# A change to a kernel

A Trainium2 kernel in raw Bass. Each change is traced through the code before it is run; then its result is given, and at the end why.

## The inputs

From the reference program:

~~~python
kernel_name = 'mk_gnn_ffn_d2_gnn_r32_1cc710'
~~~

The reference program's inputs, by name, type and shape:

~~~text
x: float32 [3125, 256]
src: int32 [50000]
dst: int32 [50000]
edge_weight: float32 [50000]
L0_gnn_weight: float32 [256, 256]
L0_gnn_bias: float32 [256]
L0_ffn_W_gat: float32 [256, 16]
L0_ffn_att_src: float32 [4, 4]
L0_ffn_att_dst: float32 [4, 4]
L0_ffn_b_gat: float32 [16]
L0_ffn_ln_gamma: float32 [16]
L0_ffn_ln_beta: float32 [16]
L0_ffn_W1: float32 [4, 256, 512]
L0_ffn_b1: float32 [4, 512]
L0_ffn_W2: float32 [4, 512, 256]
L0_ffn_b2: float32 [4, 256]
L0_ffn_edge_index: int32 [2, 32768]
L1_gnn_W1: float32 [256, 256]
L1_gnn_as1: float32 [4, 64]
L1_gnn_ad1: float32 [4, 64]
L1_gnn_b1: float32 [256]
L1_gnn_W2: float32 [256, 256]
L1_gnn_as2: float32 [4, 64]
L1_gnn_ad2: float32 [4, 64]
L1_gnn_b2: float32 [256]
L1_gnn_WN: float32 [256, 256]
L1_gnn_asN: float32 [4, 64]
L1_gnn_adN: float32 [4, 64]
L1_gnn_bN: float32 [256]
L1_ffn_Wr: float32 [256, 8]
L1_ffn_br: float32 [8]
L1_ffn_W1: float32 [8, 256, 512]
L1_ffn_b1: float32 [8, 512]
L1_ffn_W2: float32 [8, 512, 256]
L1_ffn_b2: float32 [8, 256]
L1_ffn_gamma: float32 [256]
L1_ffn_beta: float32 [256]
~~~

## The kernel

This version passes the check below. Parts that the changes do not touch are left out, as marked.

~~~python
from contextlib import ExitStack
import concourse.bass as bass
from concourse import mybir
P = 128
N = 3125
D = 256
E = 50000
EG = 32768
NT = (N + P - 1) // P
LAST = N - (NT - 1) * P
F = 512
WORK = 17476
PERM = 5
ALONE = 5
COPIES = 4
GN = 5
HEADS = 4
QD = 4
GROUP = 24
DB = 32
STEP = 2.0 ** 50
NS = 4 * NT
# ... lines 23 to 30 left out
AX = mybir.AxisListType
# ... lines 32 to 34 left out
I32 = mybir.dt.int32
# ... lines 36 to 43 left out
        self.eng, self.sem, self.n, self.base, self.i, self.per = eng, sem, 0, 0, None, 0
    def enter(self, i, per):
        self.i, self.per, self.base, self.n = i, per, self.base + self.n, 0
    def leave(self, trips):
        assert self.n == self.per, (self.n, self.per)
        self.i, self.base, self.n = None, self.base + self.per * trips, 0
    def next(self, ins):
        ins.then_inc(self.sem, 1)
        self.n += 1
        at = self.base + self.n
        self.eng.wait_ge(self.sem, at if self.i is None else self.i * self.per + at)
def setup(nc, block, m, x_in):
    made, zeroed, iotas = m.sem("const_made"), m.sem("x_zeroed"), m.sem("iota_made")
    steps, prefixed = m.sem("setup_steps"), m.sem("setup_prefixed")
# ... lines 58 to 90 left out
    def _(sp):
        sp.dma_start(m.x[:, 0:NT - 1, :], x_in[0:(NT - 1) * P, :].rearrange("(t p) d -> p t d", p=P)).then_inc(m.x_loaded, 16)
        sp.wait_ge(zeroed, 1)
        sp.dma_start(m.x[0:LAST, NT - 1, :], x_in[(NT - 1) * P:N, :]).then_inc(m.x_loaded, 16)
# ... lines 95 to 100 left out
    ps_before, ps_total, ps_own = m.psum[0][:, 0:NT], m.psum[0][:, 64:64 + NT], m.psum[0][:, 128:128 + NT]
    pe.wait_ge(keyed, 1)
    for k, at, n in blocks:
        ins = nc.tensor.transpose(m.psum[1][0:n, k * P:(k + 1) * P], hi[:, at:at + n], m.ident[:, :])
    ins.then_inc(turned, 1)
    for g in range(groups):
        hots = m.rank_hot[g % 2]
# ... lines 108 to 126 left out
    width = len(blocks) * P
    keys = m.rank_keys[:, 0:width]
    ps_before, ps_total, ps_own = m.psum[0][:, 0:NT], m.psum[0][:, 64:64 + NT], m.psum[0][:, 128:128 + NT]
    total, add, total_i = small
    def mark(g, b):
        ins = nc.vector.tensor_scalar(m.rank_hot[g % 2][:, b, 0:width], keys, float(g * NT + b), None, ALU.is_equal)
# ... lines 133 to 136 left out
    for k, at, n in blocks:
        ins = nc.vector.tensor_copy(keys[0:n, k * P:(k + 1) * P], m.psum[1][0:n, k * P:(k + 1) * P])
    chain.next(ins)
    for slot in slots:
        ins = nc.vector.memset(slot, 0.0)
# ... lines 142 to 144 left out
        at = slice(g * NT, (g + 1) * NT)
# ... lines 146 to 174 left out
    loaded, cleared, rec_filled = (m.sem(f"{name}_{s}") for s in ("loaded", "cleared", "recfilled"))
    steps, spans, spanned, passed, brought = (m.sem(f"{name}_{s}") for s in ("steps", "spans", "spanned", "passed", "brought"))
    keyed, turned, hot, owned, ends, sums, counted, taken = (
        m.sem(f"{name}_{s}") for s in ("keyed", "turned", "hot", "owned", "ends", "sums", "counted", "taken"))
    key, hi, val = m.sort_key[:, 0:fc], m.sort_hi[:, 0:fc], m.sort_val[:, 0:fc]
    w, lo_i, place = m.sort_w[:, 0:fc], m.sort_lo[:, 0:fc], m.sort_place[:, 0:fc]
    small = m.sort_small
    own, total, nchunk, cend, add = (small[:, k, 0:NT] for k in range(5))
    total_i = m.sort_small_i[:, :]
    slots = m.sort_hi2[:, 0:fc], m.sort_row_f[:, 0:fc]
    span, ps_span = m.fine_span, m.psum[1][:, 0:P]
    past, ps_bucket = m.work[0:NT, 0:ncol], m.psum[2][:, 0:ncol]
# ... lines 187 to 192 left out
        for to, part in ((val, val_in), (w, w_in)):
# ... lines 194 to 199 left out
    def _(dve):
        nc.vector.memset(key, NT * P).then_inc(cleared, 1)
        nc.vector.memset(val, 0)
        nc.vector.memset(w, 0.0).then_inc(cleared, 1)
        nc.vector.memset(m.empty, 0.0).then_inc(cleared, 1)
    setup(nc, block, m, x_in)
    @block.sync
    def _(sp):
        sp.wait_ge(rec_filled, 16 * COPIES)
    @block.tensor
    def _(pe):
        rank_on_tensor(nc, pe, m, fc, 1, keyed, turned, hot, owned, ends, sums, counted, taken, hi, own)
        pe.wait_ge(spans, 1)
        nc.tensor.transpose(ps_span, span[:, 0, :], m.ident[:, :]).then_inc(spanned, 1)
        pe.wait_ge(passed, 1)
        nc.tensor.matmul(ps_bucket, m.ones[0:NT, :], past, start=True, stop=True).then_inc(counted, 1)
    @block.vector
    def _(dve):
        chain = Chain(dve, steps)
# ... lines 219 to 248 left out
        self.loaded, self.cleared = m.sem(f"{name}_loaded"), m.sem(f"{name}_cleared")
# ... lines 250 to 256 left out
    def load(self, sp):
        pf, rest = self.edges // self.fc, self.edges % self.fc
        sp.wait_ge(self.cleared, 1)
        for to, part in self.parts:
            sp.dma_start(to[0:pf, :], part[0:pf * self.fc].rearrange("(p f) -> p f", f=self.fc)).then_inc(self.loaded, 16)
            if rest:
                sp.dma_start(to[pf:pf + 1, 0:rest], part[pf * self.fc:self.edges].rearrange("(p f) -> p f", f=rest)).then_inc(self.loaded, 16)
# ... lines 264 to 267 left out
    steps, spans, spanned, hots, summed = (m.sem(f"{name}_{s}") for s in ("steps", "spans", "spanned", "hots", "summed"))
    keyed, turned_in, hot, owned, ends, sums, counted, taken = (
        m.sem(f"{name}_{s}") for s in ("keyed", "turnedin", "hot", "owned", "ends", "sums", "counted", "taken"))
    key, hi, val = keys.key, m.sort_hi[:, 0:fc], keys.val
    lo_i, place, slot = m.sort_lo[:, 0:fc], m.sort_place[:, 0:fc], m.sort_w[:, 0:fc]
    row, valid = m.sort_row[:, 0:fc], m.sort_hi2[:, 0:fc]
    small = m.fine_small
    own, nchunk, cend = small[:, 0, :], small[:, 1, :], small[:, 2, :]
    total, add = (small[:, 3 + k, 0:NT] for k in range(2))
    total_i = m.fine_small_i[:, 0:NT]
    slots = slot, m.sort_row_f[:, 0:fc]
    span, ps_span = m.fine_span, m.psum[1][:, 0:2 * P].rearrange("p (k n) -> p k n", k=2)
    turned = m.fine_turned[0:NS, :]
# ... lines 281 to 293 left out
        chain = Chain(dve, steps)
# ... lines 295 to 335 left out
    built, scaled, moved, steps = (m.sem(f"{name}_{s}") for s in ("built", "scaled", "moved", "steps"))
    ps = [m.psum[k][:, 0:NCS] for k in range(3)]
    ring = m.turned_ring
    RS = len(ring)
# ... lines 340 to 349 left out
    def _(act):
        for f in range(TURNED):
            s = ring[f % RS]
            act.wait_ge(built, f + 1)
            nc.scalar.activation(s.row[:, 0, :], s.raw, ACT.Copy, scale=m.turned_high[:, f:f + 1])
            nc.scalar.activation(s.row[:, 1, :], s.raw, ACT.Copy, scale=m.turned_low[:, f:f + 1])
            nc.scalar.activation(s.wide_row, s.raw, ACT.Copy, scale=record[:, f, 2:3]).then_inc(scaled, 1)
    @block.tensor
    def _(pe):
        for f in range(TURNED):
            s = ring[f % RS]
            pe.wait_ge(scaled, f + 1)
            for k in range(2):
                nc.tensor.matmul(ps[k], s.row[:, k, :], s.col, start=f == 0, stop=f == TURNED - 1)
            nc.tensor.matmul(ps[2], s.wide_row, s.wide_col, start=f == 0, stop=f == TURNED - 1).then_inc(moved, 1)
    def unpack(dve):
        chain = Chain(dve, steps)
# ... lines 367 to 381 left out
    col_hot = [m.perm_col[s][:, 0:ncol] for s in range(PERM)]
    row_hot = m.perm_row
# ... lines 384 to 398 left out
    def _(act):
        for f in range(fc):
            if scaled_by_act(f):
                s = f % PERM
                act.wait_ge(built, f + 1)
                nc.scalar.activation(row_hot[s][:, 0, :], m.perm_raw[s], ACT.Copy, scale=high[:, f:f + 1])
                nc.scalar.activation(row_hot[s][:, 1, :], m.perm_raw[s], ACT.Copy, scale=low[:, f:f + 1]).then_inc(scaled, 1)
# ... lines 406 to 432 left out
    steps, back = m.sem(f"{name}_steps"), m.sem(f"{name}_back")
    parts = m.work[:, 0:COPIES * 3 * ncol].rearrange("p (k c) -> p k c", k=COPIES)
    @block.sync
    def _(sp):
        sp.wait_ge(ranked, 1)
        for k in range(COPIES):
            sp.wait_ge(m.scatter_sent[k], 16 * ((columns_for(edges) - TURNED) // COPIES))
            sp.dma_start(parts[:, k, :], rec_dram[k][0:P * ncol, :].rearrange("(p c) k -> p (c k)", p=P)).then_inc(back, 16)
    @block.vector
    def _(dve):
        chain = Chain(dve, steps)
# ... lines 444 to 454 left out
        self.summed, self.squared, self.filled, self.steps, self.done = (
            m.sem(f"{name}_{s}") for s in ("summed", "squared", "filled", "steps", "done"))
        self.mean, self.var, self.std = (m.stats[:, k, 0:NT] for k in range(3))
        self.m, self.src, self.dst = m, src, dst
    def sums(self, nc, chain, g):
        at = slice(g * GN, (g + 1) * GN)
        chain.next(nc.vector.tensor_reduce(self.mean[:, at], self.src[:, at, :], AX.X, ALU.add))
        nc.vector.tensor_scalar(self.mean[:, at], self.mean[:, at], -1.0 / D, None, ALU.mult).then_inc(self.summed, 1)
    def squares(self, nc, act, g):
        at = slice(g * GN, (g + 1) * GN)
# ... lines 465 to 471 left out
    def scale(self, nc, dve, chain, g):
        at = slice(g * GN, (g + 1) * GN)
        dve.wait_ge(self.squared, g + 1)
        chain.next(nc.vector.reciprocal(self.std[:, at], self.std[:, at]))
        for t in range(g * GN, (g + 1) * GN):
            ins = nc.vector.tensor_scalar(self.dst[:, t, :], self.src[:, t, :], self.mean[:, t:t + 1], self.std[:, t:t + 1], ALU.add, ALU.mult)
        ins.then_inc(self.done, 1)
def norm_rows(nc, block, m, norm, loaded=None):
# ... lines 480 to 482 left out
        chain = Chain(dve, norm.steps)
# ... lines 484 to 492 left out
    def _(act):
        for g in range(groups):
            norm.squares(nc, act, g)
class Weights:
    def __init__(self, m, name, w_in, src_in, dst_in, bias_in):
        self.m, self.ins = m, (w_in, src_in, dst_in, bias_in)
        self.loaded, self.steps = m.sem(f"{name}_loaded"), m.sem(f"{name}_steps")
    def load(self, sp):
        m = self.m
        w_in, src_in, dst_in, bias_in = self.ins
        sp.dma_start(m.next_w[:, :, 0:D], w_in.rearrange("(k p) n -> p k n", p=P)).then_inc(self.loaded, 16)
        sp.dma_start(m.att[:, 0, :], src_in.rearrange("h c -> (h c)").partition_broadcast(P)).then_inc(self.loaded, 16)
        sp.dma_start(m.att[:, 1, :], dst_in.rearrange("h c -> (h c)").partition_broadcast(P)).then_inc(self.loaded, 16)
        sp.dma_start(m.next_bias, bias_in.partition_broadcast(P)).then_inc(self.loaded, 16)
    def fold(self, nc, dve):
        m = self.m
        chain = Chain(dve, self.steps)
        dve.wait_ge(self.loaded, 64)
        for k in range(2):
# ... lines 512 to 518 stand in the diff
    w1 = dh + 1 if att else dh
    hw = HEADS * w1
    rw = hw + HEADS if att else width
    loaded, turned, copied, made, taken, stored, steps = (
        m.sem(f"{name}_{s}") for s in ("loaded", "turned", "copied", "made", "taken", "stored", "steps"))
# ... lines 524 to 526 left out
    if prior is not None:
        scaled, moved, placed, after = (m.sem(f"{name}_{s}") for s in ("scaled", "moved", "placed", "settled"))
    if norm is not None:
        after = norm.done
    sums = m.acc[:, :, :].rearrange("p t d -> p (t d)")[:, 0:NS * (dh + 1)].rearrange("p (s w) -> p s w", s=NS)
# ... lines 532 to 535 left out
    TB = 3
    ps_t = [m.psum[j][:, 0:2 * P].rearrange("p (k n) -> p k n", k=2) for j in range(TB)]
    n_w = width + 2 * HEADS if att else width
    ps_h = [m.psum[TB + j][:, 0:n_w] for j in range(TB)]
# ... lines 540 to 542 left out
    rows = m.acc
    xt = m.slot_xt
# ... lines 545 to 548 left out
    def _(sp):
        if not early:
            sp.dma_start(wt[:, :, 0:width], w_in.rearrange("(k p) n -> p k n", p=P)).then_inc(loaded, 16)
        if att and not early:
            sp.dma_start(m.att[:, 0, 0:width], att_src.rearrange("h c -> (h c)").partition_broadcast(P)).then_inc(loaded, 16)
            sp.dma_start(m.att[:, 1, 0:width], att_dst.rearrange("h c -> (h c)").partition_broadcast(P)).then_inc(loaded, 16)
# ... lines 555 to 560 stand in the diff
        if att:
            sp.wait_ge(at_taken, (NT + 3) // 4)
            sp.dma_start(at_dram[:, :], m.at_rows[0:2 * HEADS, :]).then_inc(stored, 16)
            n_stored += 1
        sp.wait_ge(stored, 16 * n_stored)
# ... lines 566 to 638 left out
        def _(pool):
            for g in range(NT // GN):
                pool.wait_ge(scaled, g + 1)
                for out, part in places(g)[:POOLED]:
                    ins = nc.gpsimd.tensor_copy(out, part)
                ins.then_inc(moved, 1)
    @block.vector
    def _(dve):
        chain = Chain(dve, steps)
# ... lines 648 to 707 left out
def sum_edges(nc, block, m, name, table, rec, index, bucket, bias_in, graphs):
    hot, summed, taken, biased, built, scaled, moved, steps, loaded, unpacked = (
        m.sem(f"{name}_{s}") for s in ("hot", "summed", "taken", "biased", "built", "scaled", "moved", "steps", "loaded", "unpacked"))
    own = columns_for(EG)
    fc = LATER + own
    row_hot = m.perm_row
# ... lines 714 to 719 left out
        n, per = fc, ready - behind - 1 - between
        return max(0, min(n, max(min(c * n // per, LATER), (c - between) * n // per)))
    f = m.sums
    RS, PS = len(f.rows), len(f.hot)
    landed = [m.dma_sem(f"{name}_landed{s}") for s in range(RS)]
# ... lines 725 to 727 left out
    def _(sp):
        sp.dma_start(m.bias[:, :], bias_in.partition_broadcast(P)).then_inc(loaded, 16)
# ... lines 730 to 747 left out
        chain = Chain(dve, steps)
# ... lines 749 to 779 left out
    def _(pool):
        for c in range(NCS):
            if c >= RS:
                pool.wait_ge(summed, c - RS + 1)
            nc.gpsimd.indirect_dma_start(
                out=f.rows[c % RS][:, :], out_offset=None, in_=table,
                in_offset=bass.IndirectOffsetOnAxis(ap=index[:, c:c + 1], axis=0)).then_inc(landed[c % RS], 16)
# ... lines 787 to 813 left out
def attend_edges(nc, block, m, name, width, table, at_dram, nch, lows, rows_in, bucket, own_hot, starts, trip_count, weights=None, expert=None):
    dh = width // HEADS
    w1 = dh + 1
    hw = HEADS * w1
    rw = hw + HEADS
    U = GROUP // QD
    s_ = lambda n: m.sem(f"{name}_{n}")
    passed, staged, fenced, masked, turned, reduced, lifted, leaked, top, exped, shrunk, turned2, evacd, summed, taken, steps, acc_in, at_in, tabled, ready = (
        s_(n) for n in ("passed", "staged", "fenced", "masked", "turned", "reduced", "lifted", "leaked", "top", "exped", "shrunk", "turned2", "evacd", "summed", "taken", "steps",
                        "accin", "atin", "tabled", "ready"))
    landed = [m.dma_sem(f"{name}_landed{s}") for s in range(U)]
    f = m.flash
    rows = [f.rows[s][:, :, 0:rw] for s in range(U)]
    acc = m.acc[:, :, :].rearrange("p t d -> p (t d)")[:, 0:NS * w1].rearrange("p (s w) -> p s w", s=NS)
# ... lines 828 to 833 left out
    reset = f.reset[:, 0:2 * nch]
# ... lines 835 to 837 left out
    least, most = -(-edges // (P * GROUP)) - 2, nch // GROUP - 2
# ... lines 839 to 860 left out
        trips = pool.value_load(trip_count, min_val=least, max_val=most)
# ... lines 862 to 893 left out
        def body(q, k, turn, last=None):
# ... lines 895 to 932 left out
        trips = dve.value_load(trip_count, min_val=least, max_val=most)
# ... lines 934 to 950 left out
        def stage(q, s):
            nc.scalar.copy(f.index[s][:, :], rows_in[:, bass.ds(q * QD, QD)]).then_inc(staged, 1)
# ... lines 953 to 1051 left out
def finish_layer(nc, block, m, name, norm, routing):
# ... lines 1053 to 1132 left out
    def _(dve):
# ... lines 1134 to 1147 left out
        def join(g):
            tiles = slice(GN * g, GN * (g + 1))
# ... lines 1150 to 1162 left out
    return out
def gate_nodes(nc, block, m, name, b_in, gamma_in, beta_in):
# ... lines 1165 to 1171 stand in the diff
            n *= d
        v = m.work[:, at[0]:at[0] + n]
# ... lines 1174 to 1179 left out
    rank = take(NT * NE).rearrange("p (t e) -> p t e", t=NT)
# ... lines 1181 to 1187 left out
    def _(sp):
        for k, a in enumerate((b_in, gamma_in, beta_in)):
            sp.dma_start(m.bias[:, k * W:(k + 1) * W], a.partition_broadcast(P)).then_inc(loaded, 16)
    @block.vector
    def _(dve):
# ... lines 1193 to 1213 left out
        nc.vector.tensor_tensor(sc, sc, wide(top, NE), ALU.subtract).then_inc(to_exp, 1)
        chain.next(nc.vector.tensor_scalar(rank, rank, 2.0, None, ALU.is_lt))
        dve.wait_ge(exped, 1)
        chain.next(nc.vector.tensor_tensor(sc, sc, rank, ALU.mult))
        chain.next(nc.vector.tensor_reduce(tot, sc, AX.X, ALU.add))
# ... lines 1219 to 1229 stand in the diff
    chain.next(nc.vector.tensor_tensor(gt, at_j, at_i, ALU.is_gt))
    chain.next(nc.vector.tensor_tensor(eq, at_j, at_i, ALU.is_equal))
    chain.next(nc.vector.tensor_tensor(eq, eq, m.lower[:, 0:ne, 0:ne].unsqueeze(1).to_broadcast([P, nt, ne, ne]), ALU.mult))
# ... lines 1233 to 1237 left out
def route(nc, block, m, name, wr_in, br_in, w1_in, b1_in, w2_in, b2_in):
    NE = 8
# ... lines 1240 to 1253 left out
    rank = work[:, 12830:12838]
    sel, val, num = work[:, 12840:12856].rearrange("p (k e) -> p k e", k=2), work[:, 12856:12858], work[:, 12858:12860]
# ... lines 1256 to 1313 left out
    def on_scalar(act):
# ... lines 1315 to 1322 left out
def load_expert(nc, sp, m, e, s, params, loaded):
    w1_in, b1_in, w2_in, b2_in = params
    sp.dma_start(m.w1[s][:, :, :], w1_in[e].rearrange("(k p) f -> p k f", p=P)).then_inc(loaded, 16)
    with nc.allow_non_contiguous_dma(reason="512 biases to the partitions of their features"):
# ... lines 1327 to 1334 stand in the diff
    ps_y = [m.psum[4 + j % 4][:, 0:D] for j in range(GN)]
    trips = NT // GN
# ... lines 1337 to 1350 stand in the diff
            w1 = m.w1[e % 2]
            for f in range(KF):
                pe.wait_ge(gelud, i * KF + (e * trips * KF + f + 1))
# ... lines 1354 to 1358 left out
        def show(e, i, s):
            w2 = m.w2[e % 2]
            pe.wait_ge(gelud, i * KF + (e * trips * KF + KF + 2))
            pe.wait_ge(added, i * GN + (e * NT + 1))
            for j in range(GN):
                if j >= 4:
                    pe.wait_ge(added, i * GN + (e * NT + j - 2))
                for k in range(KF):
# ... lines 1367 to 1391 stand in the diff
    def _(act):
        def gelu(e, i, s):
            for f in range(KF):
                act.wait_ge(hidden, i * KF + (e * trips * KF + f + 1))
                act.wait_ge(made, i * GN + (e * NT + 1))
                nc.scalar.activation(ht[s][:, f, :].rearrange("p (a n) -> p a n", a=2), ps_h[f % 2], ACT.Gelu,
# ... lines 1398 to 1422 stand in the diff
                    gelu(e, i * 2 + u, (e + u) % 2)
            gelu(e, trips - 1, e % 2)
    @block.vector
    def _(dve):
        def add(e, i):
            for j in range(GN):
                t = i * GN + j
                gate = m.gates[:, e, bass.ds(t, 1)]
                if e:
                    dve.wait_ge(added, i * GN + (e * NT + j - NT + 2))
                nc.vector.scalar_tensor_tensor(out[:, t, :], m.b2[e % 2][:, :], gate, out[:, t, :], ALU.mult, ALU.add).then_inc(biased, 1)
                dve.wait_ge(made, i * GN + (e * NT + j + GN + 2))
# ... lines 1435 to 1450 stand in the diff
                    dve.wait_ge(added, e * NT + (i + 1) * GN + 1)
# ... lines 1452 to 1467 stand in the diff
        self.m, self.norm = m, norm
    def begin(self, nc, dve):
        m = self.m
        dve.wait_ge(self.loaded, 32)
        nc.vector.tensor_tensor(m.x[:, :, :], m.x[:, :, :], m.prod[:, 0, :].unsqueeze(1).to_broadcast([P, NT, D]), ALU.add).then_inc(self.based, 1)
        dve.wait_ge(self.based, 1)
    def group(self, nc, dve, g):
# ... lines 1475 to 1480 left out
    def load(self, block, gamma_in, beta_in):
        m = self.m
        @block.sync
        def _(sp):
            sp.dma_start(m.bias[:, :], gamma_in.partition_broadcast(P)).then_inc(self.loaded, 16)
            sp.dma_start(m.prod[:, 0, :], beta_in.partition_broadcast(P)).then_inc(self.loaded, 16)
# ... lines 1487 to 1498 left out
class Memory:
    turn = 0
    semaphores = None
def memory(nc, ctx):
    m = Memory()
    def sb(name, shape, dt=F32):
        return ctx.enter_context(nc.sbuf_tensor(name, shape, dt))
# ... lines 1506 to 1569 left out
    m.pid_i = m.work[:, 300:302].bitcast(I32)
    m.iotac, m.pid, m.dummy, m.lower = sb("iotac", [P, NCF]), sb("pid", [P, 2]), sb("dummy_rows", [P, 2]), sb("lower", [P, 8, 8])
# ... lines 1572 to 1578 stand in the diff
    m.slot_xt = [m.work[:, 256 * j:256 * (j + 1)].rearrange("p (k n) -> p k n", k=2) for j in range(4)]
    m.w_mat = m.work[:, 1100:1100 + 2 * (D + 2 * HEADS)].rearrange("p (k n) -> p k n", k=2)
    m.at_rows = m.work[:, 2000:2000 + NT * P]
    at = [0]
    def view(*shape):
# ... lines 1584 to 1600 left out
    slots = GROUP // QD
# ... lines 1602 to 1612 left out
    other = view(2, F), view(4, D), view(4), view(D)
    assert at[0] <= 12000
# ... lines 1615 to 1620 stand in the diff
    m.psum = [m.psum_all[:, k, :] for k in range(8)]
    return m
SEMAPHORES = 52
class Stage:
# ... lines 1625 to 1628 left out
    def __enter__(self):
# ... lines 1630 to 1632 left out
        numbers = iter(range(mine, mine + SEMAPHORES))
        m.sem = lambda name: self.ctx.enter_context(nc.semaphore(name, num=next(numbers)))
# ... lines 1635 to 1637 left out
        def _(sp):
            sp.sem_clear(range(other, other + SEMAPHORES))
# ... lines 1640 to 1642 left out
        self.block.__exit__(*error)
        return self.ctx.__exit__(*error)
# ... lines 1645 to 1650 stand in the diff
        ends_gate = nc.dram_tensor("ends_gate", [2 * HEADS, NT * P], F32).ap()
        ends_att = nc.dram_tensor("ends_att", [2 * HEADS, NT * P], F32).ap()
        sorted_dram = [nc.dram_tensor(f"sorted{c}", [P * NCS + P, 3], F32).ap() for c in range(COPIES)]
        xn, hidden = m.xn[:, :, :], m.hidden
        m.scatter_sent = [m.dma_sem(f"scatter_sent{k}") for k in range(COPIES)]
# ... lines 1656 to 1661 stand in the diff
            _, _, nch = graphs[k]
            place_fine(nc, block, m, f"place{k}", keys[k - 1], nch, m.fine_record[k - 1], m.bucket[k][:, :], m.own_hot[k - 1][0:NS, :],
# ... lines 1664 to 1670 left out
            def _(dve):
                for part in keys:
                    part.clear(nc)
# ... lines 1674 to 1680 left out
            def _(dve):
                dve.sem_inc(ranked, 1)
# ... lines 1683 to 1685 left out
        with Stage(nc, m) as block:
            sum_edges(nc, block, m, "sum", table_sum, m.rec[:, :], m.index, m.bucket[0], a["L0_gnn_bias"],
# ... lines 1688 to 1695 stand in the diff
            return Weights(m, f"l{k}w", *(a["L1_gnn_" + s] for s in layers[k]))
        with Stage(nc, m) as block:
# ... lines 1698 to 1705 stand in the diff
            with Stage(nc, m) as block:
                attend_edges(nc, block, m, f"l{k}e", D, table_att, ends_att, NCF, m.lows[1], m.sources[1], m.bucket[2], m.own_hot[1][0:NS, :],
                             m.starts[1][:, :], m.trips[0:1, 2:3], weights=weights(k + 1) if k + 1 < len(layers) else None)
        with Stage(nc, m) as block:
            norm = Norm(m, "norm4", xn, xn)
            end = Finish(m, norm)
# ... lines 1712 to 1718 stand in the diff
        "L0_ffn_edge_index", "L1_gnn_W1", "L1_gnn_as1", "L1_gnn_ad1", "L1_gnn_b1", "L1_gnn_W2", "L1_gnn_as2", "L1_gnn_ad2",
        "L1_gnn_b2", "L1_gnn_WN", "L1_gnn_asN", "L1_gnn_adN", "L1_gnn_bN", "L1_ffn_Wr", "L1_ffn_br", "L1_ffn_W1", "L1_ffn_b1",
# ... lines 1721 to 1736 left out
~~~

## The check

Each version is built for the chip and then run in the instruction-level simulator with its race detector on. The run must end, and the outputs must be finite and agree with the reference within bounds. A version can fail by a data race, a semaphore race, a deadlock, NaN or inf, wrong values, a read of memory that it has not written, or a refusal by the build. The simulator fills memory that was never written with NaN and refuses most reads of bytes that still belong to an earlier tile. The race detector takes semaphore waits and drains, with what follows from them, as order. Queue order serves between TensorE's matmuls and transposes, except in the row-tile case below; on another engine it does not order a compute instruction's write after an earlier compute instruction's read, whatever the distance. It also counts as data races, when nothing orders them, two engines on one PSUM bank and 32-partition quadrant, reads included; two matmuls from different row tiles of one tiling mode into one bank and quadrant; and two Pool instructions in which different Q7 cores both read or both write the same 16 partitions, the cores being counted from each operand's start partition. A wait on an engine's compute instruction covers its earlier compute instructions. Most reads of SBUF or PSUM bytes last written under another tensor's name are refused, padding included.

## Change 1, to the kernel above

~~~diff
--- before.py
+++ after.py
@@ -512,7 +512,7 @@
             chain.next(nc.vector.tensor_tensor(m.prod[:, :, :], m.next_w[:, :, 0:D], m.att[:, k, :].unsqueeze(1).to_broadcast([P, 2, D]), ALU.mult))
             chain.next(nc.vector.tensor_reduce(m.next_w[:, :, D + k * HEADS:D + (k + 1) * HEADS], m.prod[:, :, :].rearrange("p k (h c) -> p k h c", h=HEADS),
                                                AX.X, ALU.add))
-def project(nc, block, m, name, w_in, width, src, table, att_src=None, att_dst=None, at_dram=None, keep_t=None, after=None, prior=None, norm=None, others=()):
+def project(nc, block, m, name, w_in, width, src, table, att_src=None, att_dst=None, at_dram=None, keep_t=None, after=None, prior=None, norm=None, others=(), keep_rows=None):
     early = w_in is None
     att = early or att_src is not None
     dh = width // HEADS
@@ -555,6 +555,9 @@
         for other in others:
             other.load(sp)
         for t in range(NT):
+            if keep_rows is not None and t % GN == 0:
+                sp.wait_ge(after, t // GN + 1)
+                sp.dma_start(keep_rows[t * P:(t + GN) * P, :].rearrange("(t p) d -> p t d", p=P), src[:, t:t + GN, :]).then_inc(m.rows_kept, 16)
             sp.wait_ge(taken, t + 1)
             sp.dma_start(table[t * P:(t + 1) * P, 0:rw], rows[:, t, 0:rw]).then_inc(stored, 16)
         n_stored = NT
@@ -1165,7 +1168,7 @@
     NE = 4
     loaded, steps, var_ready, std_ready, to_exp, exped = (m.sem(f"{name}_{s}") for s in ("loaded", "steps", "var", "std", "toexp", "exped"))
     W = 16
-    at = [11100]
+    at = [0]
     def take(*shape):
         n = 1
         for d in shape:
@@ -1219,11 +1222,13 @@
         chain.next(nc.vector.reciprocal(tot, tot))
         chain.next(nc.vector.tensor_tensor(m.gates[:, :, :].rearrange("p e t -> p t e"), sc, wide(tot, NE), ALU.mult))
     def on_scalar(act):
+        nc.scalar.activation(m.idle[:, 0:1], m.ones[:, 0:1], ACT.Sqrt)
         act.wait_ge(var_ready, 1)
         nc.scalar.activation(std, var, ACT.Sqrt).then_inc(std_ready, 1)
+        nc.scalar.activation(m.idle[:, 1:2], m.ones[:, 0:1], ACT.Exp)
         act.wait_ge(to_exp, 1)
         nc.scalar.activation(sc, sc, ACT.Exp).then_inc(exped, 1)
-    return on_scalar
+    return on_scalar, rank
 def rank_of(nc, m, chain, sc, gt, eq, rank, ne, nt):
     at_j = sc.unsqueeze(2).to_broadcast([P, nt, ne, ne])
     at_i = sc.unsqueeze(3).to_broadcast([P, nt, ne, ne])
@@ -1327,8 +1332,7 @@
         sp.dma_start(m.b1[s][:, :], b1_in[e].rearrange("(k p) -> p k", p=P)).then_inc(loaded, 16)
     sp.dma_start(m.w2[s][:, :, :], w2_in[e].rearrange("(k p) d -> p k d", p=P)).then_inc(loaded, 16)
     sp.dma_start(m.b2[s][:, :], b2_in[e].partition_broadcast(P)).then_inc(loaded, 16)
-def experts(nc, block, m, name, ne, out, params=None, turned=None, norm=None, end=None, gates=None, weights=None):
-    loaded = [m.sem(f"{name}_loaded{s}") for s in range(2)]
+def experts(nc, block, m, name, ne, out, turned, norm, end):
     hidden, gelud, made, added, biased = (m.sem(f"{name}_{s}") for s in ("hidden", "gelud", "made", "added", "biased"))
     half = GN * P // 2
     ps_h = [m.psum_all[:, 2 * b:2 * b + 2, 0:half] for b in range(2)]
@@ -1337,14 +1341,6 @@
     assert trips % 2 == 1
     KF = F // P
     ht = [m.work[:, s * KF * GN * P:(s + 1) * KF * GN * P].rearrange("p (k n) -> p k n", k=KF) for s in range(2)]
-    @block.sync
-    def _(sp):
-        if params is not None:
-            for e in range(1, ne):
-                if e >= 2:
-                    sp.wait_ge(added, NT * (e - 1) + 1)
-                load_expert(nc, sp, m, e, e % 2, params, loaded[e % 2])
-            weights.load(sp)
     @block.tensor
     def _(pe):
         def hide(e, i):
@@ -1367,25 +1363,18 @@
                     ins = nc.tensor.matmul(ps_y[j], ht[s][:, k, j * P:(j + 1) * P], w2[:, k, :], start=k == 0, stop=k == KF - 1)
                 ins.then_inc(made, 1)
         pe.sem_inc(made, GN + 1)
-        if params is not None:
-            pe.wait_ge(m.expert_early, 64)
-        else:
-            pe.wait_ge(turned, NT)
-            pe.wait_ge(m.expert_first[0], 32)
+        pe.wait_ge(turned, NT)
+        pe.wait_ge(m.expert_first[0], 32)
         hide(0, 0)
-        if params is None:
-            pe.wait_ge(m.expert_got[0], 32)
+        pe.wait_ge(m.expert_got[0], 32)
         for e in range(ne):
             with pe.Fori(0, trips // 2) as i:
                 for u in range(2):
                     hide(e, i * 2 + (u + 1))
                     show(e, i * 2 + u, (e + u) % 2)
             if e + 1 < ne:
-                if params is not None:
-                    pe.wait_ge(loaded[(e + 1) % 2], 64 * (e // 2 + 1))
-                else:
-                    pe.wait_ge(m.expert_first[e + 1], 32)
-                    pe.wait_ge(m.expert_got[e + 1], 32)
+                pe.wait_ge(m.expert_first[e + 1], 32)
+                pe.wait_ge(m.expert_got[e + 1], 32)
                 hide(e + 1, 0)
             show(e, trips - 1, e % 2)
     @block.scalar
@@ -1398,25 +1387,14 @@
                                      bias=m.b1[e % 2][:, f:f + 1]).then_inc(gelud, 1)
         act.sem_inc(gelud, 2)
         for e in range(ne):
-            if params is not None and e == 0:
-                act.wait_ge(m.expert_early, 64)
-            elif params is not None:
-                act.wait_ge(loaded[e % 2], 64 * ((e + 1) // 2))
-            else:
-                act.wait_ge(m.expert_first[e], 32)
-            if norm is not None and e == ne - 1:
+            act.wait_ge(m.expert_first[e], 32)
+            if e == ne - 1:
                 for i in range(trips):
                     gelu(e, i, (e + i) % 2)
                     if i >= 2:
                         norm.squares(nc, act, i - 2)
                 for g in range(trips - 2, trips):
                     norm.squares(nc, act, g)
-                continue
-            if gates is not None and e == 0:
-                for i in range(trips):
-                    gelu(e, i, (e + i) % 2)
-                    if i == 0:
-                        gates(act)
                 continue
             with act.Fori(0, trips // 2) as i:
                 for u in range(2):
@@ -1435,16 +1413,10 @@
                 dve.wait_ge(biased, i * GN + (e * NT + j + 1))
                 nc.vector.scalar_tensor_tensor(out[:, t, :], ps_y[j], gate, out[:, t, :], ALU.mult, ALU.add).then_inc(added, 1)
         dve.sem_inc(added, 1)
-        if end is not None:
-            end.begin(nc, dve)
+        end.begin(nc, dve)
         for e in range(ne):
-            if params is not None and e == 0:
-                dve.wait_ge(m.expert_early, 64)
-            elif params is not None:
-                dve.wait_ge(loaded[e % 2], 64 * ((e + 1) // 2))
-            else:
-                dve.wait_ge(m.expert_got[e], 32)
-            if norm is not None and e == ne - 1:
+            dve.wait_ge(m.expert_got[e], 32)
+            if e == ne - 1:
                 chain = Chain(dve, norm.steps)
                 for i in range(trips):
                     add(e, i)
@@ -1452,16 +1424,262 @@
                     norm.sums(nc, chain, i)
                     if i:
                         norm.scale(nc, dve, chain, i - 1)
-                        if end is not None:
-                            end.group(nc, dve, i - 1)
+                        end.group(nc, dve, i - 1)
                 norm.scale(nc, dve, chain, trips - 1)
-                if end is not None:
-                    end.group(nc, dve, trips - 1)
+                end.group(nc, dve, trips - 1)
                 continue
             with dve.Fori(0, trips) as i:
                 add(e, i)
-            if weights is not None and e == ne - 2:
+def chosen_experts(nc, block, m, name, out, params, rows_dram, y_dram, gate_params, norm, weights):
+    NE, K, SIDE = 4, 2, NT + 2
+    TILES, KF, BATCH = K * SIDE, F // P, 6
+    loaded, chosen, counted, steps, hotted, matched, listed, numbered = (
+        m.sem(f"{name}_{s}") for s in ("loaded", "chosen", "counted", "steps", "hotted", "matched", "listed", "numbered"))
+    equal, turned, copied, staged, hidden, gelud, made, evacd, combined = (
+        m.sem(f"{name}_{s}") for s in ("equal", "turned", "copied", "staged", "hidden", "gelud", "made", "evacd", "combined"))
+    f = m.chosen
+    RS, YS, BS = len(f.rows), len(f.y), len(f.back)
+    landed = [m.sem(f"{name}_landed{s}") for s in range(RS)]
+    stored = [m.sem(f"{name}_stored{s}") for s in range(YS)]
+    fetched = [m.sem(f"{name}_fetched{s}") for s in range(BS)]
+    w1_in, b1_in, w2_in, b2_in = params
+    slots = f.weights
+    ps_before, ps_total = m.psum[1][:, 0:K * NE * NT], m.psum[2][:, 0:K * NE * NT]
+    ps_list = m.psum[1][:, 256:256 + TILES]
+    ps_t = [m.psum[b][:, 0:2 * P].rearrange("p (k n) -> p k n", k=2) for b in (0, 7)]
+    ps_h = [m.psum[3 + b] for b in range(2)]
+    ps_y = [m.psum[5 + b][:, 0:D] for b in range(2)]
+    FROM = SIDE + 7
+    def returns(c):
+        n, per = NT, TILES - FROM
+        return range((c - FROM) * n // per, (c + 1 - FROM) * n // per) if c >= FROM else range(0)
+    def numbers(engine, c):
+        return nc.values_load_multi_w_load_instructions(f.number_i[0:1, c:c + BATCH], [engine], min_val=0, max_val=NE - 1,
+                                                        skip_runtime_bounds_check_because="3 minus a count of at most three true comparisons")[1]
+    @block.vector
+    def _(dve):
+        chain = Chain(dve, steps)
+        chain.next(nc.vector.memset(f.reset, 1.0))
+        chain.next(nc.vector.memset(f.reset.rearrange("p (e t) -> p e t", t=NT)[:, :, 0], 0.0))
+        chain.next(nc.vector.memset(f.reset8, 1.0))
+        chain.next(nc.vector.memset(f.reset8.rearrange("p (k e) -> p k e", k=K)[:, :, 0], 0.0))
+        chain.next(nc.vector.tensor_scalar(f.token, m.iota[:, 0:NT], float(P), m.pid[:, 0:1], ALU.mult, ALU.add))
+    on_scalar, mask = gate_nodes(nc, block, m, "gates", *gate_params)
+    @block.sync
+    def _(sp):
+        for e in range(1, NE):
+            to = slots[:, NE - 1 - e, :]
+            sp.dma_start(to[:, 0:2 * F].rearrange("p (k f) -> p k f", k=2), w1_in[e].rearrange("(k p) f -> p k f", p=P)).then_inc(loaded, 16)
+            with nc.allow_non_contiguous_dma(reason="512 biases to the partitions of their features"):
+                sp.dma_start(to[:, 2 * F + KF * D:2 * F + KF * D + KF], b1_in[e].rearrange("(k p) -> p k", p=P)).then_inc(loaded, 16)
+            sp.dma_start(to[:, 2 * F:2 * F + KF * D].rearrange("p (k d) -> p k d", k=KF), w2_in[e].rearrange("(k p) d -> p k d", p=P)).then_inc(loaded, 16)
+            sp.dma_start(to[:, 2 * F + KF * D + KF:], b2_in[e].partition_broadcast(P)).then_inc(loaded, 16)
+        weights.load(sp)
+        for c in range(TILES):
+            sp.wait_ge(evacd, c + 1)
+            sp.dma_start(y_dram[c // SIDE][c % SIDE * P:(c % SIDE + 1) * P, :], f.y[c % YS]).then_inc(stored[c % YS], 16)
+    @block.gpsimd
+    def _(pool):
+        def fetch(c):
+            if c % SIDE == 0:
+                pool.wait_ge(listed, c // SIDE + 1)
+            if c >= RS:
+                pool.wait_ge(turned, c - RS + 1)
+            nc.gpsimd.indirect_dma_start(
+                out=f.rows[c % RS], out_offset=None, in_=rows_dram,
+                in_offset=bass.IndirectOffsetOnAxis(ap=f.list_i[:, c:c + 1], axis=0)).then_inc(landed[c % RS], 16)
+        def bring_back(n):
+            if n % NT == 0:
+                for s in range(YS):
+                    pool.wait_ge(stored[s], 16 * len(range(s, SIDE * (n // NT + 1), YS)))
+            if n >= BS:
+                pool.wait_ge(combined, n - BS + 1)
+            nc.gpsimd.indirect_dma_start(
+                out=f.back[n % BS], out_offset=None, in_=y_dram[n // NT],
+                in_offset=bass.IndirectOffsetOnAxis(ap=f.place_i[:, n:n + 1], axis=0)).then_inc(fetched[n % BS], 16)
+        pool.wait_ge(m.rows_kept, 16 * (NT // GN))
+        for c in range(TILES):
+            fetch(c)
+            for n in returns(c):
+                bring_back(n)
+        for n in range(NT, K * NT):
+            bring_back(n)
+    @block.tensor
+    def _(pe):
+        def turn(c):
+            pe.wait_ge(landed[c % RS], 16 * (c // RS + 1))
+            if c >= 2:
+                pe.wait_ge(copied, c - 1)
+            for k in range(2):
+                ins = nc.tensor.transpose(ps_t[c % 2][:, k, :], f.rows[c % RS][:, k * P:(k + 1) * P], m.ident[:, :])
+            ins.then_inc(turned, 1)
+        def hide(c):
+            pe.wait_ge(copied, c + 1)
+            pe.wait_ge(staged, c + 1)
+            if c >= 2:
+                pe.wait_ge(gelud, KF * (c - 1))
+            for j in range(KF):
+                for k in range(2):
+                    ins = nc.tensor.matmul(ps_h[c % 2][:, j * P:(j + 1) * P], f.w1[c % 2][:, k, j * P:(j + 1) * P], f.xt[c % len(f.xt)][:, k, :],
+                                           start=k == 0, stop=k == 1)
+                ins.then_inc(hidden, 1)
+        def show(c, e):
+            if c >= 2:
+                pe.wait_ge(evacd, c - 1)
+            for k in range(KF):
+                pe.wait_ge(gelud, KF * c + k + 1)
+                ins = nc.tensor.matmul(ps_y[c % 2], f.ht[c % 2][:, k, :], slots[:, e, 2 * F + k * D:2 * F + (k + 1) * D], start=k == 0, stop=k == KF - 1)
+            ins.then_inc(made, 1)
+        pe.wait_ge(chosen, 1)
+        nc.tensor.matmul(ps_before, m.before[:, :], f.sel, start=True, stop=True)
+        nc.tensor.matmul(ps_total, m.ones[:, :], f.sel, start=True, stop=True).then_inc(counted, 1)
+        for k in range(K):
+            for t in range(NT):
+                if t % GN == 0:
+                    pe.wait_ge(hotted, (k * NT + t) // GN + 1)
+                ins = nc.tensor.matmul(ps_list[:, k * SIDE:(k + 1) * SIDE], f.row_hot[:, k * NT + t, :], f.col_hot[:, k * NT + t, :],
+                                       start=t == 0, stop=t == NT - 1)
+            ins.then_inc(matched, 1)
+        turn(0)
+        turn(1)
+        pe.wait_ge(numbered, 1)
+        pe.wait_ge(m.expert_early, 64)
+        pe.wait_ge(loaded, 64 * (NE - 1))
+        hide(0)
+        for c in range(TILES):
+            if c + 2 < TILES:
+                turn(c + 2)
+            if c + 1 < TILES:
+                hide(c + 1)
+            if c % BATCH == 0:
+                e = numbers(mybir.EngineType.PE, c)
+            show(c, e[c % BATCH])
+    @block.scalar
+    def _(act):
+        def copy(c):
+            act.wait_ge(turned, c + 1)
+            nc.scalar.copy(f.xt[c % len(f.xt)], ps_t[c % 2]).then_inc(copied, 1)
+        on_scalar(act)
+        nc.scalar.activation(m.idle[:, 2:3], m.ones[:, 0:1], ACT.Gelu)
+        copy(0)
+        copy(1)
+        act.wait_ge(numbered, 1)
+        act.wait_ge(m.expert_early, 64)
+        act.wait_ge(loaded, 64 * (NE - 1))
+        for c in range(TILES):
+            if c % BATCH == 0:
+                e = numbers(mybir.EngineType.Activation, c)
+            if c + 2 < TILES:
+                copy(c + 2)
+            if c >= 2:
+                act.wait_ge(made, c - 1)
+            for j in range(KF):
+                act.wait_ge(hidden, KF * c + j + 1)
+                nc.scalar.activation(f.ht[c % 2][:, j, :], ps_h[c % 2][:, j * P:(j + 1) * P], ACT.Gelu,
+                                     bias=slots[:, e[c % BATCH], 2 * F + KF * D + j:2 * F + KF * D + j + 1]).then_inc(gelud, 1)
+        for g in range(NT // GN):
+            norm.squares(nc, act, g)
+    @block.vector
+    def _(dve):
+        chain = Chain(dve, m.sem(f"{name}_more"))
+        by = lambda a: a.rearrange("p (k e t) -> p k e t", k=K, e=NE)
+        sel, flat = by(f.sel), [P, K * NE, NT]
+        lists = [sel[:, k, :, :].rearrange("p e t -> p t e") for k in range(K)]
+        pairs = f.pairs.rearrange("p (t i j) -> p t i j", t=NT, i=NE)
+        earlier = f.earlier.rearrange("p (t e) -> p t e", t=NT)
+        chain.next(nc.vector.tensor_tensor(pairs, mask.unsqueeze(2).to_broadcast([P, NT, NE, NE]),
+                                           m.lower[:, 0:NE, 0:NE].unsqueeze(1).to_broadcast([P, NT, NE, NE]), ALU.mult))
+        chain.next(nc.vector.tensor_reduce(earlier, pairs, AX.X, ALU.add))
+        chain.next(nc.vector.scalar_tensor_tensor(lists[0], earlier, 1.0, mask, ALU.is_lt, ALU.mult))
+        nc.vector.tensor_tensor(lists[1], mask, lists[0], ALU.subtract).then_inc(chosen, 1)
+        dve.wait_ge(counted, 1)
+        chain.next(nc.vector.tensor_copy(f.total, ps_total))
+        nc.vector.tensor_tensor(f.place, ps_before, f.total, ALU.subtract)
+        chain.next(nc.vector.tensor_tensor_scan(f.upto, f.reset, f.total, 0.0, ALU.mult, ALU.add))
+        nc.vector.tensor_tensor(f.place, f.place, f.upto, ALU.add)
+        chain.next(nc.vector.tensor_scalar(f.count, f.upto.rearrange("p (e t) -> p e t", t=NT)[:, :, NT - 1], float(P - 1), None, ALU.add))
+        chain.next(nc.vector.tensor_copy(f.count_i, f.count))
+        chain.next(nc.vector.tensor_scalar(f.count_i, f.count_i, 7, None, ALU.logical_shift_right))
+        chain.next(nc.vector.tensor_copy(f.tiles, f.count_i))
+        chain.next(nc.vector.tensor_tensor_scan(f.ends, f.reset8, f.tiles, 0.0, ALU.mult, ALU.add))
+        chain.next(nc.vector.tensor_tensor(f.base, f.ends, f.tiles, ALU.subtract))
+        chain.next(nc.vector.tensor_scalar(f.base, f.base, float(P), None, ALU.mult))
+        by_expert = f.place.rearrange("p (e t) -> p e t", t=NT)
+        chain.next(nc.vector.tensor_tensor(by_expert, by_expert, f.base.unsqueeze(2).to_broadcast(flat), ALU.add))
+        chain.next(nc.vector.tensor_tensor(f.place, f.place, f.sel, ALU.mult))
+        chain.next(nc.vector.tensor_reduce(f.pos.rearrange("p (k t) -> p k t", k=K), by(f.place).rearrange("p k e t -> p k t e"), AX.X, ALU.add))
+        chain.next(nc.vector.tensor_copy(f.place_i, f.pos))
+        nc.vector.tensor_scalar(f.row_i, f.place_i, P - 1, None, ALU.bitwise_and)
+        chain.next(nc.vector.tensor_scalar(f.col_i, f.place_i, 7, None, ALU.logical_shift_right))
+        nc.vector.tensor_copy(f.row, f.row_i)
+        chain.next(nc.vector.tensor_copy(f.col, f.col_i))
+        def hots(k):
+            for g in range(NT // GN):
+                at = slice(k * NT + g * GN, k * NT + (g + 1) * GN)
+                n = k * (NT // GN) + g + 1
+                nc.vector.tensor_tensor(f.col_hot[:, at, :], m.iota[:, 0:SIDE].unsqueeze(1).to_broadcast([P, GN, SIDE]),
+                                        f.col[:, at].unsqueeze(2).to_broadcast([P, GN, SIDE]), ALU.is_equal).then_inc(equal, 1)
+                nc.vector.tensor_tensor(f.row_hot[:, at, :], m.iota[:, :].unsqueeze(1).to_broadcast([P, GN, P]),
+                                        f.row[:, at].unsqueeze(2).to_broadcast([P, GN, P]), ALU.is_equal)
+                dve.wait_ge(equal, n)
+                nc.vector.tensor_tensor(f.col_hot[:, at, :], f.col_hot[:, at, :],
+                                        f.token[:, g * GN:(g + 1) * GN].unsqueeze(2).to_broadcast([P, GN, SIDE]), ALU.mult).then_inc(hotted, 1)
+        def take_list(k):
+            dve.wait_ge(matched, k + 1)
+            nc.vector.tensor_copy(f.list_i[:, k * SIDE:(k + 1) * SIDE], ps_list[:, k * SIDE:(k + 1) * SIDE]).then_inc(listed, 1)
+        hots(0)
+        past = f.past.rearrange("p (k c e) -> p k c e", k=K, c=SIDE)
+        bounds = f.ends.rearrange("p (k e) -> p k e", k=K)[:, :, 0:NE - 1]
+        chain.next(nc.vector.tensor_tensor(past, m.iota[:, 0:SIDE].unsqueeze(1).unsqueeze(3).to_broadcast([P, K, SIDE, NE - 1]),
+                                           bounds.unsqueeze(2).to_broadcast([P, K, SIDE, NE - 1]), ALU.is_ge))
+        chain.next(nc.vector.tensor_reduce(f.number.rearrange("p (k c) -> p k c", k=K), past, AX.X, ALU.add))
+        take_list(0)
+        chain.next(nc.vector.tensor_scalar(f.number, f.number, -1.0, float(NE - 1), ALU.mult, ALU.add))
+        nc.vector.tensor_copy(f.number_i, f.number).then_inc(numbered, 1)
+        hots(1)
+        chain.next(nc.vector.tensor_tensor(by(f.place), sel, m.gates[:, :, :].unsqueeze(1).to_broadcast([P, K, NE, NT]), ALU.mult))
+        chain.next(nc.vector.tensor_reduce(f.gate.rearrange("p (k t) -> p k t", k=K), by(f.place).rearrange("p k e t -> p k t e"), AX.X, ALU.add))
+        take_list(1)
+        def evacuate(c, e):
+            dve.wait_ge(made, c + 1)
+            if c >= YS:
+                dve.wait_ge(stored[c % YS], 16 * (c // YS))
+            nc.vector.tensor_tensor(f.y[c % YS], ps_y[c % 2], slots[:, e, 2 * F + KF * D + KF:], ALU.add).then_inc(evacd, 1)
+        def combine(n):
+            t = n % NT
+            dve.wait_ge(fetched[n % BS], 16 * (n // BS + 1))
+            if n >= NT:
+                dve.wait_ge(combined, n - NT + 1)
+            nc.vector.scalar_tensor_tensor(out[:, t, :], f.back[n % BS], f.gate[:, n:n + 1], out[:, t, :], ALU.mult, ALU.add).then_inc(combined, 1)
+        dve.wait_ge(numbered, 1)
+        dve.wait_ge(m.expert_early, 64)
+        dve.wait_ge(loaded, 64 * (NE - 1))
+        e = {}
+        def stage(c):
+            if c % BATCH == 0:
+                e.update(zip(range(c, c + BATCH), numbers(mybir.EngineType.DVE, c)))
+            if c >= 2:
+                dve.wait_ge(hidden, KF * (c - 1))
+            nc.vector.tensor_copy(f.w1[c % 2].rearrange("p k f -> p (k f)"), slots[:, e[c], 0:2 * F]).then_inc(staged, 1)
+        stage(0)
+        stage(1)
+        for c in range(TILES):
+            if c + 2 < TILES:
+                stage(c + 2)
+            evacuate(c, e.pop(c))
+            if c == FROM - 4:
                 weights.fold(nc, dve)
+            for n in returns(c):
+                combine(n)
+        norm_chain = Chain(dve, norm.steps)
+        for g in range(NT // GN):
+            for n in range(NT + g * GN, NT + (g + 1) * GN):
+                combine(n)
+            dve.wait_ge(combined, NT + (g + 1) * GN)
+            norm.sums(nc, norm_chain, g)
+            if g:
+                norm.scale(nc, dve, norm_chain, g - 1)
+        norm.scale(nc, dve, norm_chain, NT // GN - 1)
 class Finish:
     def __init__(self, m, norm):
         self.loaded, self.based, self.scaled, self.made, self.stored = (m.sem(f"fin_{s}") for s in ("loaded", "based", "scaled", "made", "stored"))
@@ -1572,7 +1790,7 @@
     m.stats = sb("stats", [P, 3, NT])
     m.eps = sb("eps", [P, 1])
     m.bias, m.prod, m.att = sb("bias", [P, D]), sb("prod", [P, 2, D]), sb("att", [P, 2, D])
-    m.small, m.idle = sb("small", [P, 16]), sb("idle", [P, 1])
+    m.small, m.idle = sb("small", [P, 16]), sb("idle", [P, 3])
     m.gates = sb("gates", [P, 4, NT])
     m.expert_rows = sb("expert_rows", [P, 14], I32)
     m.finish_rows = [m.work[:, b:b + GN * D].rearrange("p (t d) -> p t d", t=GN) for b in (0, GN * D, 2 * GN * D)]
@@ -1615,6 +1833,30 @@
     at[0] = 15000
     m.w1, m.w2, m.b1, m.b2 = zip((view(2, F), view(4, D), view(4), view(D)), other)
     assert at[0] <= WORK
+    f = m.chosen = Memory()
+    at[0] = 15000 - 3 * 2308
+    f.weights = view(4, 2308)
+    at[0] = 2000
+    f.rows, f.y, f.w1 = [view(D) for _ in range(4)], [view(D) for _ in range(4)], [view(2, F) for _ in range(2)]
+    f.xt, f.ht = [view(2, P) for _ in range(3)], [view(4, P) for _ in range(2)]
+    assert at[0] <= 15000 - 3 * 2308
+    at_flat = [0]
+    def small(n, dt=F32):
+        v = flat[:, at_flat[0]:at_flat[0] + n]
+        at_flat[0] += n
+        return v if dt == F32 else v.bitcast(dt)
+    f.sel, f.place, f.upto, f.total, f.reset = (small(8 * NT) for _ in range(5))
+    f.pairs, f.earlier, f.token = small(16 * NT), small(4 * NT), small(NT)
+    f.count, f.tiles, f.ends, f.base, f.reset8 = (small(8) for _ in range(5))
+    f.count_i = small(8, I32)
+    f.pos, f.row, f.col, f.gate = (small(2 * NT) for _ in range(4))
+    f.place_i, f.row_i, f.col_i = (small(2 * NT, I32) for _ in range(3))
+    f.past, f.number = small(6 * (NT + 2)), small(2 * (NT + 2))
+    f.number_i, f.list_i = (small(2 * (NT + 2), I32) for _ in range(2))
+    f.back = [small(D) for _ in range(8)]
+    f.col_hot = small(2 * NT * (NT + 2)).rearrange("p (c n) -> p c n", c=2 * NT)
+    assert at_flat[0] <= 2 * NT * P
+    f.row_hot = m.acc[:, :, :].rearrange("p t d -> p (t d)")[:, 0:2 * NT * P].rearrange("p (c n) -> p c n", c=2 * NT)
     m.next_w = m.rec[:, 0:2 * (D + 2 * HEADS)].rearrange("p (k n) -> p k n", k=2)
     m.next_bias = m.rec[:, 600:600 + D]
     m.psum_all = ctx.enter_context(nc.psum_tensor("psum", [P, 8, 512], F32))
@@ -1645,6 +1887,8 @@
 def program(nc, a, y_out):
     with ExitStack() as ctx:
         m = memory(nc, ctx)
+        table_rows = nc.dram_tensor("table_rows", [NT * P, D], F32).ap()
+        table_y = [nc.dram_tensor(f"table_y{k}", [(NT + 2) * P, D], F32).ap() for k in range(2)]
         table_sum = nc.dram_tensor("table_sum", [NT * P, D], F32).ap()
         table_gate = nc.dram_tensor("table_gate", [NT * P, 24], F32).ap()
         table_att = nc.dram_tensor("table_att", [NT * P, D + 2 * HEADS], F32).ap()
@@ -1656,6 +1900,7 @@
         m.expert_early = m.dma_sem("expert_early")
         m.expert_got = [m.dma_sem(f"expert_got{k}") for k in range(2)]
         m.expert_first = [m.dma_sem(f"expert_first{k}") for k in range(2)]
+        m.rows_kept = m.dma_sem("rows_kept")
         m.x_loaded = m.dma_sem("x_loaded")
         graphs = (None, (a["L0_ffn_edge_index"][1], a["L0_ffn_edge_index"][0], NCFG), (a["dst"], a["src"], NCF))
         def place(block, k):
@@ -1688,8 +1933,8 @@
                       [(m.fine_record[k], (NCFG, NCF)[k], m.lows[k][:, :], m.sources[k][:, :]) for k in (1, 0)])
         with Stage(nc, m) as block:
             norm = Norm(m, "norm1", m.x[:, :, :], xn)
-            project(nc, block, m, "gate", a["L0_ffn_W_gat"], 16, m.xn, table_gate, a["L0_ffn_att_src"], a["L0_ffn_att_dst"], ends_gate, keep_t=m.xt,
-                    norm=norm)
+            project(nc, block, m, "gate", a["L0_ffn_W_gat"], 16, m.xn, table_gate, a["L0_ffn_att_src"], a["L0_ffn_att_dst"], ends_gate, norm=norm,
+                    keep_rows=table_rows)
         layers = (("W1", "as1", "ad1", "b1"), ("W2", "as2", "ad2", "b2"), ("WN", "asN", "adN", "bN"))
         first_experts = a["L0_ffn_W1"], a["L0_ffn_b1"], a["L0_ffn_W2"], a["L0_ffn_b2"]
         def weights(k):
@@ -1698,8 +1943,8 @@
             attend_edges(nc, block, m, "gatt", 16, table_gate, ends_gate, NCFG, m.lows[0], m.sources[0], m.bucket[1], m.own_hot[0][0:NS, :],
                          m.starts[0][:, :], m.trips[0:1, 1:2], expert=first_experts)
         with Stage(nc, m) as block:
-            gates = gate_nodes(nc, block, m, "gates", a["L0_ffn_b_gat"], a["L0_ffn_ln_gamma"], a["L0_ffn_ln_beta"])
-            experts(nc, block, m, "ffn0", 4, m.x, first_experts, gates=gates, norm=Norm(m, "norm2", m.x[:, :, :], xn), weights=weights(0))
+            chosen_experts(nc, block, m, "ffn0", m.x, first_experts, table_rows, table_y,
+                           (a["L0_ffn_b_gat"], a["L0_ffn_ln_gamma"], a["L0_ffn_ln_beta"]), Norm(m, "norm2", m.x[:, :, :], xn), weights(0))
         for k in range(len(layers)):
             with Stage(nc, m) as block:
                 project(nc, block, m, f"l{k}p", None, D, m.xn if k == 0 else hidden, table_att, at_dram=ends_att, prior=k - 1 if k else None)
@@ -1712,7 +1957,7 @@
             end.load(block, a["L1_ffn_gamma"], a["L1_ffn_beta"])
             routing = route(nc, block, m, "route", a["L1_ffn_Wr"], a["L1_ffn_br"], a["L1_ffn_W1"], a["L1_ffn_b1"], a["L1_ffn_W2"], a["L1_ffn_b2"])
             turned = finish_layer(nc, block, m, "finish", Norm(m, "norm3", m.x[:, :, :], xn), routing)
-            experts(nc, block, m, "ffn1", 2, m.xn, turned=turned, norm=norm, end=end)
+            experts(nc, block, m, "ffn1", 2, m.xn, turned, norm, end)
             end.store(block, y_out)
 _INS = ["x", "src", "dst", "edge_weight", "L0_gnn_weight", "L0_gnn_bias", "L0_ffn_W_gat", "L0_ffn_att_src", "L0_ffn_att_dst",
         "L0_ffn_b_gat", "L0_ffn_ln_gamma", "L0_ffn_ln_beta", "L0_ffn_W1", "L0_ffn_b1", "L0_ffn_W2", "L0_ffn_b2",
~~~

### Trace

1. The hunks in order.
- `project`: new `keep_rows`; SP waits on `after` and stores `src` groups to DRAM, incrementing `m.rows_kept`.
- `gate_nodes`: scratch moves from `work` 11100 to 0; dummy Sqrt and Exp into `m.idle`; `rank` is returned.
- `experts`: the `params`, `gates` and `weights` branches go.
- `chosen_experts` is new: TILES = 54, SIDE = 27, BATCH = 6, FROM = 34, RS = YS = 4, BS = 8; PSUM banks 0 to 7; about 34 semaphores.
- `memory`: `idle` is widened to 3; `f.*` views on `work`, `flat` and `acc`.
- `program`: `table_rows`, `table_y`, `rows_kept`; the gate `project` loses `keep_t`; new calls.

2. `keep_rows`. `after = norm.done` counts one per group, and SP waits for 1..5 at t = 0, 5, .., 20. Rows run to 25·128 = 3200, the size of `table_rows`. Pool waits for `16 * (NT // GN)` = 80. The counts agree.

3. `experts`. The surviving branches are the `params is None` ones, and the call passes `turned, norm, end` in signature order. The removed waits belonged to the removed SP loads only.

4. Space in `work`. `f.weights` spans 8076 to 17308, below 17476. Slot 3 starts at 15000, which is `w1[0], w2[0], b1[0], b2[0]`: 1024 + 1024 + 4 + 256 = 2308, holding expert 0, guarded by `m.expert_early`. From 2000: 1024 + 1024 + 2048 + 768 + 1024 = 5888, ending at 7888 ≤ 8076. `flat`: 1000 + 525 + 48 + 200 + 150 + 216 + 108 + 2048 + 1350 = 5645 ≤ 6400. The definition of `flat` and the sizes taken by `gate_nodes` are left out.

5. PSUM bank 1 holds `ps_before` (columns 0:200) and `ps_list` (256:310). DVE reads it in `tensor_tensor(f.place, ps_before, ...)`, and the next `chain.next` covers that read before `hotted` reaches 1. Is `take_list(0)` concurrent with the k = 1 matmuls? It waits `matched` ≥ 1. The k = 1 matmuls wait `hotted` ≥ 6, incremented in `hots(1)`, later on DVE than `take_list(0)`; a wait on that instruction covers the earlier copy. `take_list(1)` waits `matched` ≥ 2, after all 50 matmuls. The second `start=True` clears bits in a bank whose first group has finished. Bank 1 is ordered.

6. Banks 0 and 7 (`ps_t`). `turn(c)` waits `copied` ≥ c − 1, which is `copy(c-2)`, the previous reader of that bank; `copy(c)` waits `turned` ≥ c + 1. For `f.xt[c % 3]`, `copy(3)` rewrites slot 0, read by `hide(0)`; `turn(3)` stands after `hide(0)` on PE and ACT waits on `turn(3)`, so it is covered. Banks 5 and 6: `show(c)` waits `evacd` ≥ c − 1 and `evacuate(c)` waits `made` ≥ c + 1, leaving no overlap.

7. Banks 3 and 4. `ps_h = [m.psum[3 + b] for b in range(2)]` is one whole bank per tile parity. `hide(c)` writes `ps_h[c % 2][:, j * P:(j + 1) * P]` for j = 0..3: columns 0:128, 128:256, 256:384, 384:512 of the same bank on all 128 partitions. `ins.then_inc(hidden, 1)` stands inside the j loop, so `hidden` rises after each j. ACT runs `act.wait_ge(hidden, KF * c + j + 1)` and then reads `ps_h[c % 2][:, j * P:(j + 1) * P]`.
For c = 0, j = 0, ACT waits `hidden` ≥ 1, met by the second matmul of `hide(0)`, and reads bank 3, columns 0:128. PE goes straight on to j = 1, writing bank 3, columns 128:256.
Does PE wait for that read? The only `gelud` wait in `hide` is before the loop, under `c >= 2`, for `KF * (c - 1)`, the Gelus of tile c − 2. Inside the j loop there is none.
Does an earlier ACT wait cover all eight matmuls? `copy(2)` precedes the Gelus of c = 0 and waits `turned` ≥ 3. On PE the order is `turn(0)`, `turn(1)`, `hide(0)`, then `turn(2)` in trip 0. So `turn(2)` follows the whole of `hide(0)`, and the wait on it covers those matmuls. The suspicion fails for c = 0.

8. The same test for later trips. In ACT trip c, `copy(c + 2)` waits for `turn(c + 2)`, issued in PE trip c; `hide(c)` was issued in PE trip c − 1. For c = 27, `turn(29)` follows `hide(27)`: covered. This holds while `c + 2 < TILES`, so up to c = 51.
For c = 52 there is no `copy(54)`. The last copy, `copy(53)` in ACT trip 51, waits `turned` ≥ 54. PE trip 51 is `turn(53)`, `hide(52)`, `show(51)`: `turn(53)` precedes `hide(52)` and covers nothing of it. The other wait is `act.wait_ge(made, c - 1)` = 51, which is `show(50)` in trip 50, earlier still. ACT then waits `hidden` ≥ 209, the j = 0 pair of `hide(52)`, and reads bank 3 while the j = 1..3 matmuls into bank 3 are unordered with it.
For c = 53: `made` ≥ 52 is `show(51)`, before `hide(53)` in trip 52; `hidden` ≥ 213 covers only j = 0, on bank 4.
The Trainium skill, "PSUM — Partial Sum Buffer", states that two engines on one bank and quadrant collide even at different columns, and the check counts that as a data race. Tiles 52 and 53 have it.

9. DVE neighbours. `tensor_tensor(f.place, ps_before, f.total)` follows the chained copy; the add into `f.place` follows the chained scan, which covers it; the multiply by `f.base` comes after further chain waits. `f.row_i` is covered by the chained shift before `tensor_copy(f.row, ...)`. `stage(c)` rewrites `f.w1[c % 2]` after `hidden` ≥ 4(c − 1), the end of `hide(c-2)`. `f.ht[c % 2]` is rewritten after `made` ≥ c − 1. `f.row_hot` lies on `acc`; the lines of `gate_nodes` that may read `acc` are left out.

10. Deadlock? `returns(34)` = range(0, 1) and `returns(53)` = range(23, 25), giving 25 in all. `bring_back(0)` in Pool trip 34 waits for stores of tiles 0..26 (7, 7, 7, 6 per slot); these need `fetch` only up to 28 or so, already issued. `combine(0)` comes in DVE trip 34 and needs Pool trip 34, where `fetch(34)` waits `turned` ≥ 31, reached in PE trip 28. `bring_back(8)` waits `combined` ≥ 1, which `combine(0)` in DVE trip 34 gives. `bring_back(25)` waits for all 54 stores, which need DVE trip 53, whose combines need only Pool trip 53. No cycle appears.

11. Capacity. Each list holds 3200 tokens over at most four experts: 25 + 3 = 28 tiles would need four partial groups, but list 0 can never pick expert 3 and list 1 never expert 0 when two are chosen, so three groups need at most 27 = SIDE. Padding entries give token 0, a written row. `numbers` covers 54 = 9·6 exactly. Whether the builder accepts `slots[:, e, ...]` with a register index on a matmul operand and a bias, the Trainium skill does not say.

12. Weighing. The printed lines show one fault: the Gelu read of `ps_h` at c = 52 and 53 is unordered with the later matmuls of the same `hide` into the same bank, because the covering `copy(c + 2)` is absent there. The missing order does not depend on the schedule. No earlier fault follows from the printed code. The forecast is a PSUM bank conflict reported as a data race on bank 3 at tile 52.

Verdict before the run: it fails with a data race (chance of passing: 12 in 100).

### Result

The version failed with a data race.

~~~text
PsumBankConflict: PSUM bank conflict (core 0): Activation READ(psum) and the earlier PE WRITE(psum) both use PSUM bank 3, partitions 0-31, and nothing orders them: the earlier instruction is PE instruction #6012 and engine Activation is only synchronized with PE instructions through #6006.
Prior Instruction I-28300 :  PE Matmult out=[dt.float32@psum_set+1920:[[4096, 128], [1, 128]]] in=[dt.float32@work_set+6480:[[17476, 128], [1, 128]], dt.float32@work_set+4944:[[17476, 128], [1, 128]]] start_tensor_calc=False stop_tensor_calc=True tile_size=(128, 128) tile_position=(0, 0)  update:S[ffn0_hidden]++1
Current Instruction I-30482 : ACT Activation out=[dt.float32@work_set+6864:[[17476, 128], [1, 128]]] in=[dt.float32@psum_set+1536:[[4096, 128], [1, 128]], dt.float32@work_set:R[Activation_tmp_30480][[17476, 128], [1, 1]], 1, 0] func=ActivationFunctionType.Gelu  update:S[ffn0_gelud]++1
~~~

## Trying a fix

Step 8 found this. PE #6012 writes `psum_set+1920`, bank 3, j = 3 of `hide(52)`. The ACT Gelu reads `psum_set+1536`, j = 0, synchronized only through #6006, its own pair. One repair is to order every Gelu after all of `hide(c)`, for tiles 52 and 53 alike.

~~~diff
--- before.py
+++ after.py
@@ -1575,5 +1575,5 @@
                 act.wait_ge(made, c - 1)
             for j in range(KF):
-                act.wait_ge(hidden, KF * c + j + 1)
+                act.wait_ge(hidden, KF * (c + 1))
                 nc.scalar.activation(f.ht[c % 2][:, j, :], ps_h[c % 2][:, j * P:(j + 1) * P], ACT.Gelu,
                                      bias=slots[:, e[c % BATCH], 2 * F + KF * D + j:2 * F + KF * D + j + 1]).then_inc(gelud, 1)
~~~

`hidden` reaches `KF * (c + 1)` only at the last matmul of `hide(c)`, 212 for tile 52 and 216 for tile 53, so no matmul of that tile is left beside a Gelu read. `hide(c)` needs only the Gelus of tile c - 2, so the wait closes no cycle, and no space changes. What remains is a fault hidden so far, in the last combines, the norm or a later stage, whose lines are partly left out. Chance of passing: 80 in 100.

The patched version passed the check.

The run confirms the cure: the race at tile 52 is gone, and none is reported at tile 53; it was not run on a chip. For tiles 0 to 51 the new wait adds no order, since `copy(c + 2)` already covers `hide(c)`. At tiles 52 and 53 the patch gives up overlap of Gelus with the tile's later matmuls. The try's "needs only the Gelus of tile c - 2" leaves out that `hide(c)` also waits on `copied` and `staged`; `copy(c)` and `stage(c)` stand in trip c - 2 or before the loops, ahead of the Gelus of tile c, so the new wait still closes no cycle.

## Why change 1 failed

The rule comes from the check's text and the Trainium skill, "PSUM — Partial Sum Buffer": two engines need an order per bank and quadrant, even at different columns. Before the change these lines did not exist; `experts` has `ps_h` on two banks per parity and reads `ps_h[f % 2]`, so consecutive blocks alternate bank pairs.

By the same page, an overlap on a chip raises `PSUM_COLLISION` and mostly corrupts the read (not run).

The trace in hindsight. The trace's forecast was right, and step 8 decided it.

Step 3 is false in "belonged to the removed SP loads only": the `m.expert_early` waits went too, and the removed SP block, which incremented `loaded[e % 2]` and the semaphore of `weights`, never incremented `m.expert_early`. Step 9 is false in "the multiply by `f.base`": that instruction uses `ALU.add`.

The result settles step 11's doubt: the build accepted the register index, and the message shows it on the bias. Steps 4 and 9 rested on left-out lines (`flat`, `gate_nodes`), and step 11 on the unprinted contents of `m.lower`.

To carry over. When a producer signals once per column block of one PSUM bank, check that every matmul into the bank and quadrants that the reader touches is ordered before or after the read, be it by the reader's own wait, an earlier wait or a wait of the producer. Run the final trips by hand, where a guard such as `c + 2 < TILES` drops the wait that gave the order earlier.
